# A change to a kernel

A Trainium2 kernel in raw Bass. Each change is traced through the code before it is run; then its result is given, and at the end why.

## The inputs

From the reference program:

~~~python
kernel_name = 'mk_adaln_ffn_d2_seqx_r4_01d0be'
~~~

The reference program's inputs, by name, type and shape:

~~~text
x: float32 [16, 256, 256]
cond_1024: float32 [16, 256]
L0_cond_W: float32 [256, 512]
L0_cond_b: float32 [256]
L0_cond_alpha: float32 [256]
L0_ffn_gate_w: float32 [256, 8]
L0_ffn_gate_b: float32 [8]
L0_ffn_w1: float32 [8, 256, 1024]
L0_ffn_b1: float32 [8, 1024]
L0_ffn_w2: float32 [8, 1024, 256]
L0_ffn_b2: float32 [8, 256]
L1_cond_router_w: float32 [8, 256]
L1_cond_router_t_w: float32 [8, 256]
L1_cond_router_bias: float32 [8]
L1_cond_sw1: float32 [512, 256]
L1_cond_sw3: float32 [512, 256]
L1_cond_sw2: float32 [256, 512]
L1_cond_rw1: float32 [8, 128, 256]
L1_cond_rw2: float32 [8, 256, 128]
L1_ffn_w1: float32 [1024, 256]
L1_ffn_b1: float32 [1024]
L1_ffn_w2: float32 [256, 1024]
L1_ffn_b2: float32 [256]
~~~

## The kernel

This version passes the check below. Parts that the changes do not touch are left out, as marked.

~~~python
from contextlib import ExitStack
import concourse.bass as bass
from concourse import mybir
P = 128
BATCH, STEPS, D = 16, 256, 256
N = BATCH * STEPS
TILES = N // P
STEPS_PER_TILE = P // BATCH
DC = D // P
E = 8
F = 1024
FC = F // P
HS = 512
HSC = HS // P
GT = 4
GROUPS = TILES // GT
GN = GT * P
RING = 4
ADDED = GROUPS // 2
# ... lines 20 to 49 left out
AX = mybir.AxisListType
F32 = mybir.dt.float32
F16 = mybir.dt.float16
# ... lines 53 to 55 left out
U8 = mybir.dt.uint8
# ... lines 57 to 59 left out
STEP_GROUPS = (range(0, 2), range(2, 4), range(4, 8))
STEPS_M = len(STEP_GROUPS)
HALF_STEP = 2 * GT
# ... lines 63 to 66 left out
ROW_BUFS = 4
# ... lines 68 to 71 left out
DEFERRED = 4
def unit_order():
    order = []
    outputs = lambda g: [(g, 2 * HSC + q) for q in range(GT)]
# ... lines 76 to 81 left out
    for n in range(0, len(tail), 2):
        order += tail[n:n + 2] + rest[n:n + 2]
    return order + rest[len(tail):]
ORDER = unit_order()
UNIT = dict(enumerate(ORDER))
TAIL_UNIT = ORDER.index((GROUPS - 1, 2))
LAST_PART = ORDER.index((GROUPS - 1, 2 * HSC - 1)) + 1
def output_unit(g, q):
    return ORDER.index((g, 2 * HSC + q))
# ... lines 91 to 96 stand in the diff
C_SLOT_TILE = 0
C_BASE = C_SLOT_TILE + SLOT_TILES
C_FLOOR = C_BASE + E
# ... lines 100 to 102 left out
C_TOKEN = C_LANE + 1
# ... lines 104 to 106 left out
def build_program(nc, zT, xn, h0T, WT, b_row, alphaT, gate_wT, gate_b, w1T, b1T, w2T, b2, rwT, rtwT, rbias,
                  sw1T, sw3T, sw2T, rw1T, rw2T, fw1n, fb1T, fw2n, fb2, const, pads_d, rows_d, results_d, mrows_d, mresults_d, rweights_d, out):
    ctx = ExitStack()
    with ctx:
        def sb(name, shape, dt):
            return ctx.enter_context(nc.sbuf_tensor(name, shape, dt))
        def sem(name):
            return ctx.enter_context(nc.semaphore(name))
        ps = ctx.enter_context(nc.psum_tensor("ps", [P, 8, 512], F32))
# ... lines 116 to 123 left out
        def carve(a):
            at = [0]
            def part(n, dt=F32):
                size = n if dt == F32 else n // 2
                piece = a[:, at[0]:at[0] + size]
                at[0] += size
                assert at[0] <= a.shape[-1], at
                return piece if dt == F32 else piece.bitcast(dt)
            return part
        part = carve(area)
        x1 = part(TILES * D).rearrange("p (j d) -> p j d", d=D)
        y = part(TILES * D).rearrange("p (j d) -> p j d", d=D)
# ... lines 136 to 148 stand in the diff
        rs2 = vs[:, 1, 0:D]
        diag = vs[:, 2, 0:DC * P].rearrange("p (c n) -> p c n", c=DC)
        part_ = carve(y[:, TILES - GT:].rearrange("p q d -> p (q d)"))
# ... lines 152 to 154 left out
        bq2 = part(D)
        r_m1, r_k1, r_half = (part(STEP_TILES).rearrange("p (t a) -> p t a", a=1) for n in range(3))
        r_gate, slot_m = (part(2 * STEP_TILES).rearrange("p (k t a) -> p k t a", k=2, a=1) for n in range(2))
        work = sb("work", [P, 9216], F32)
        part = carve(work[:])
# ... lines 160 to 169 left out
        part = carve(work[:])
# ... lines 171 to 184 left out
        zero_rows = work[:, zero_at:zero_at + ROW].rearrange("p (q n) -> p q n", q=SQ)
        hrow = work[:, hrow_at:].bitcast(F16).rearrange("p (t n) -> p t n", t=HELD * RING)
        hrow_out = work[:, hrow_at:].rearrange("p (t n) -> p t n", t=HELD * RING)
# ... lines 188 to 190 left out
        part = carve(lane[:])
        xT = part(2 * 2 * DC * ST, F16).rearrange("p (b s k n) -> p b s k n", b=2, s=2, k=DC)
# ... lines 193 to 200 stand in the diff
        obuf_flat = part(2 * SQ * D)
        obuf = obuf_flat.rearrange("p (b q d) -> p b q d", b=2, q=SQ)
        stage_flat = stage[:].rearrange("p b n -> p (b n)")
        part = carve(stage_flat)
        mw_words = part(ROW_BUFS * 512).rearrange("p (b n) -> p b n", b=ROW_BUFS)
        mrow = xsn_flat[:, 0:ROW_BUFS * SQ * MROW].rearrange("p (b q n) -> p b q n", b=ROW_BUFS, q=SQ)
        part = carve(obuf_flat)
        mxT = part(2 * 2 * DC * ST, F16).rearrange("p (b s k n) -> p b s k n", b=2, s=2, k=DC)
        wq_words = wq_flat.bitcast(F32)
        part = carve(wq_words[:, 1024:])
        mw = mw_words.bitcast(F16)
# ... lines 212 to 214 left out
        hid_words = hid.rearrange("p s f n -> p (s f n)").bitcast(F32)
        part = carve(hid_words)
        mout = part(TILE_BUFS * SQ * D).rearrange("p (b q d) -> p b q d", b=TILE_BUFS, q=SQ)
# ... lines 218 to 223 stand in the diff
        h0 = sb("h0", [P, DC, BATCH], F32)
        alpha = sb("alpha", [P, DC], F32)
# ... lines 226 to 250 left out
        place = sb("place", [P, LATE, 1], F32)
# ... lines 252 to 257 left out
        inv = sb("inv", [P, 2], F32)
        sw = sb("sw", [P, FC + DC], F32)
        swr = sb("swr", [P, FC + DC], F32)
# ... lines 261 to 266 stand in the diff
        hmax = sb("hmax", [P, FC], F32)
        rtw = sb("rtw", [P, DC, E], F32)
        rw = sb("rw", [P, DC, E], F32)
        rw_s = sb("rw_s", [P, 2, DC, E], F16)
# ... lines 271 to 289 left out
        identb = sb("identb", [P, P], BF16)
# ... lines 291 to 333 left out
        bq2_in = sem("bq2_in")
# ... lines 335 to 348 left out
        out_done = sem("out_done")
# ... lines 350 to 386 left out
        bq_ready = sem("bq_ready")
# ... lines 388 to 393 left out
        wt_cp = sem("wt_cp")
        yq_m = sem("yq_m")
        yq_n = sem("yq_n")
        yq_p = sem("yq_p")
        inv_ready = sem("inv_ready")
        mx_ps = sem("mx_ps")
        x_out = sem("x_out")
        xb_ready = sem("xb_ready")
        last_out = sem("last_out")
# ... lines 403 to 408 stand in the diff
        hb_qd = sem("hb_qd")
        ob_ps = sem("ob_ps")
        ob_s = sem("ob_s")
        ob = sem("ob")
        count = {"v": 0}
        def link(dve, ins):
            count["v"] += 1
            ins.then_inc(vchain, 1)
            dve.wait_ge(vchain, count["v"])
        CH = 1024 // STEPS_PER_TILE
        def w_chunk(i, s, part):
            c, n = s // STEPS_PER_TILE, s % STEPS_PER_TILE
            at = 1024 * (c % 2) + CH * n
# ... lines 422 to 426 left out
        def route_op(dve, b, n):
            wide = [P, RING, E]
# ... lines 429 to 440 left out
            elif n in (1, 7):
                dve.tensor_reduce(m1[:], sel[:], AX.X, ALU.max).then_inc(route_step, 1)
            elif n in (2, 8):
                dve.tensor_tensor(t8[:, 0], sel[:], m1[:].broadcast_to(wide), ALU.is_equal).then_inc(route_step, 1)
            elif n in (3, 9):
                dve.tensor_tensor(t8[:, 0], t8[:, 0], pr, ALU.mult).then_inc(route_step, 1)
            elif n in (4, 10):
                dve.tensor_reduce(k1[:], t8[:, 0], AX.X, ALU.max).then_inc(route_step, 1)
# ... lines 449 to 464 left out
            elif n == 15:
                dve.tensor_reduce(slot[:], t8[:], AX.X, ALU.add).then_inc(route_step, 1)
            elif n == 16:
                dve.tensor_tensor(base[:], RANKS[:, RING * E:], base[:], ALU.add).then_inc(route_step, 1)
            else:
                if b >= HELD:
                    dve.wait_ge(row_out[b % HELD], 2 * RING * 16 * (b // HELD))
                at = RING * (b % HELD)
# ... lines 473 to 485 left out
        def early_table_op(dve, n, t, base):
# ... lines 487 to 494 left out
            elif n == 1:
                dve.tensor_scalar(full[:], full[:], MAGIC, MAGIC, ALU.add, ALU.subtract).then_inc(step, 1)
# ... lines 497 to 502 left out
            elif n == 5:
                dve.tensor_reduce(now[:, 0], past[:, 0:K, 0:E], AX.X, ALU.add).then_inc(step, 1)
            elif n == 6:
                dve.tensor_tensor(past[:, 0:K, 0:E], past[:, 0:K, 0:E], jumps(K, E), ALU.mult).then_inc(step, 1)
            elif n == 7:
                dve.tensor_reduce(now[:, 1], past[:, 0:K, 0:E], AX.X, ALU.add).then_inc(step, 1)
# ... lines 509 to 515 left out
        def late_table_op(dve, n, t):
            step, ready, experts, rooms = t
            now = tile_f[:, :, EARLY:]
            whole, half = place[:, 0:LATE_WHOLE], place[:, LATE_WHOLE:]
# ... lines 520 to 554 left out
            elif n == 15:
                ins = dve.tensor_tensor(jump[:], seg_at[:, 1:], seg_at[:, 0:SEGS], ALU.subtract)
# ... lines 557 to 560 left out
            elif n == 18:
                ins = dve.scalar_tensor_tensor(whole, number(LATE_WHOLE), pairs[:, 0:1], number(LATE_WHOLE), ALU.min, ALU.add)
            elif n == 19:
                ins = dve.tensor_scalar(half, number(HALF_TILES), pairs[:, 1:2], None, ALU.add)
            elif n == 20:
                ins = dve.tensor_tensor(*past_ends(LATE, seg_ends[:], place[:]), ALU.is_le)
            elif n == 21:
                ins = dve.tensor_reduce(now[:, 0], past[:], AX.X, ALU.add)
            elif n == 22:
                ins = dve.scalar_tensor_tensor(now[:, 0], past[:, :, E - 1:E], -float(E), now[:, 0], ALU.mult, ALU.add)
            elif n == 23:
                ins = dve.tensor_tensor(past[:], past[:], jumps(LATE, SEGS), ALU.mult)
            elif n == 24:
                ins = dve.tensor_reduce(now[:, 1], past[:], AX.X, ALU.add)
            elif n == 25:
                ins = dve.scalar_tensor_tensor(now[:, 1], now[:, 1], seg_at[:, 0:1], place[:], ALU.add, ALU.add)
# ... lines 577 to 583 left out
        def is_tile(n, k):
            return isinstance(n, int) and n == k
# ... lines 586 to 589 left out
        def stored_by(n):
            return 16 * sum(blocks_of(k) for k in range(n % 2, n + 1, 2))
        def psh(b):
            return ps[:, b].bitcast(F16)
        def unit_bank(v):
            return 4 + v % 4 if v < TILES_FROM else 5 + v % 3
# ... lines 596 to 603 stand in the diff
            pe.wait_ge(mw_used, 11)
            for k in range(DC):
                for c in range(FC):
                    last = pe.transpose(psb(3 + k)[:, c * P:(c + 1) * P],
                                        wq_n[:, 0, c * D + k * P:c * D + (k + 1) * P], identb[:])
# ... lines 609 to 641 left out
        def hid_of(g):
            if g <= DEFERRED:
                return hid1
            at = 2 * (g - DEFERRED - 1)
# ... lines 646 to 650 left out
        def mixture_pe(pe):
# ... lines 652 to 657 left out
            def transposes(g):
                rows_ = xrow[g // 4][:, g % 4].bitcast(F16)
                for s in range(2):
                    if g:
                        pe.wait_ge(xs_T, 2 * g - 1 + s)
                    for h in range(2):
                        pe.wait_ge(xn_lo if s else xn_hi, 2 * g + h + 1)
                        for k in range(DC):
                            for q in range(2 * h, 2 * h + 2):
                                last = pe.transpose(psh(s)[:, k * GN + q * P:k * GN + (q + 1) * P],
                                                    rows_[:, q, s * D + k * P:s * D + (k + 1) * P], identh[:])
                    last.then_inc(in_T, 1)
            def router(g):
# ... lines 671 to 674 left out
                for q in range(GT):
                    at = (GT * (g - STEP_GROUPS[m][0]) + q) * E
# ... lines 677 to 716 left out
            def units(a, b):
# ... lines 718 to 743 left out
            def tile_transposes(n):
# ... lines 745 to 747 left out
                rows_, wide = mrow[:, n % ROW_BUFS].bitcast(F16), P * blocks_of(n)
# ... lines 749 to 786 left out
        def mixture_act(act):
            def input_hi(g):
                for i in (2 * g, 2 * g + 1):
                    h = slice(2 * (i % 2), 2 * (i % 2) + 2)
                    act.wait_ge(x_in[i % 4], 16 * (i // 4) + 16)
                    act.activation(xrow[g // 4][:, g % 4, h].bitcast(F16)[:, :, 0:D], x1[:, 2 * i:2 * i + 2], ACT.Copy,
                                   scale=A_SCALE).then_inc(xn_hi, 1)
# ... lines 794 to 887 left out
        def mix_route_op(dve, m, n):
# ... lines 889 to 969 left out
            else:
                at = first_tile(m)
                ins = dve.tensor_copy(mslot_of[:, :, at:at + T].rearrange("p k (j a) -> p k j a", a=1), slot_m[:, :, 0:T])
            ins.then_inc(router_step, 1)
        def mixture_dve(dve):
# ... lines 975 to 1013 left out
            def units(a, b):
# ... lines 1015 to 1068 left out
            def tile_lo(n):
                wide = P * blocks_of(n)
                dve.wait_ge(mhi, n + 1)
                dve.scalar_tensor_tensor(mhid[:, n % 2, 1, 0:wide], mv[:, n % 2, 0:wide], V_SCALE, mhid[:, n % 2, 0, 0:wide],
                                         ALU.mult, ALU.subtract).then_inc(mlo, 1)
            def tile_out(n):
# ... lines 1075 to 1079 left out
                dve.tensor_tensor(mout[:, b, 0:q], ps[:, 3 + n % 2, 0:q * D].rearrange("p (q d) -> p q d", q=q),
                                  mgate[:, n % GATE_BUFS, 0:q].broadcast_to([P, q, D]), ALU.mult).then_inc(mout_set, 1)
# ... lines 1082 to 1091 left out
            def combine(g):
# ... lines 1093 to 1096 left out
                dve.tensor_tensor_reduce(yg, yg, routed[b][:, :, 1], scale=1.0, scalar=-FAR, op0=ALU.add, op1=ALU.max,
                                         accum_out=ymax[:, g:g + 1]).then_inc(combined, 1)
            tile_out(SLOT_TILES - 1)
            for v in range(TAIL_UNIT, UNITS * GROUPS):
                shared(v)
                if UNIT[v] == (GROUPS - 1, 5):
                    combine(0)
                if v == LAST_PART:
# ... lines 1105 to 1220 stand in the diff
            link(dve, dve.tensor_scalar(b, b, MAGIC, MAGIC, ALU.add, ALU.subtract))
            return dve.tensor_tensor(b, b, scale, ALU.mult)
# ... lines 1223 to 1246 stand in the diff
            link(dve, dve.tensor_tensor(hmax[:], hmax[:], fb1[:], ALU.add))
            dve.tensor_reduce(pmax[:, 1:2], hmax[:], AX.X, ALU.max).then_inc(mx_in, 1)
            dve.wait_ge(mx_ps, 2)
            link(dve, dve.tensor_reduce(gmax[:, 1:2], ps[:, 7, 0:P], AX.X, ALU.max))
# ... lines 1251 to 1301 stand in the diff
                pool.wait_ge(router_step, MIX_OPS * (step_of(g) + 1))
                pool.wait_ge(xn_lo, 2 * g + 2)
                pool.wait_ge(tok_set, 1 + g // 4)
                for k in range(2):
                    for q in range(GT):
                        at = GT * g + q
                        pool.indirect_dma_start(out=rows_flat, in_=xrow[g // 4][:, g % 4, q], in_offset=None,
                                                out_offset=bass.IndirectOffsetOnAxis(ap=mslot_of[:, k, at:at + 1], axis=0))\
                            .then_inc(moved[g // 2], 16)
            for n in range(SLOT_TILES):
# ... lines 1312 to 1314 left out
                for q in range(blocks_of(n)):
                    pool.indirect_dma_start(out=mresults_d, in_=mout[:, b, q], in_offset=None,
                                            out_offset=bass.IndirectOffsetOnAxis(ap=mdest[:, n % GATE_BUFS, q], axis=0))\
                        .then_inc(mstored[b], 16)
        def ffn_pool(pool):
            pool.wait_ge(lo1, HSC * GROUPS)
# ... lines 1321 to 1334 stand in the diff
                tile(n, n // 2, n % 2)
            with eng.Fori(0, LOOPED // 2) as i:
# ... lines 1337 to 1352 left out
        def experts_pe(pe):
            pe.wait_ge(w_lo, STEPS)
            pe.wait_ge(table_ready, 1)
            def tile(n, m, p):
# ... lines 1357 to 1360 left out
                wide, xrows = P * blocks_of(n), rows_T(n, p)
# ... lines 1362 to 1384 left out
        def experts_act(act):
            def tile(n, m, p):
                for f in range(FC):
# ... lines 1388 to 1392 left out
                    wide = P * blocks_of(n)
                    act.activation(v4[:, f % 4, 0:wide], ps[:, f % 4, 0:wide], ACT.Relu, bias=b1_now[:, p, f:f + 1],
                                   scale=A_SCALE / W_SCALE).then_inc(l1_v, 1)
            slot_tiles(act, tile)
        def all_rows_out(eng, batches):
            for b in range(batches - HELD, batches):
                eng.wait_ge(row_out[b % HELD], 2 * RING * 16 * (b // HELD + 1))
        def split_piece(dve, c):
# ... lines 1401 to 1405 left out
            src = stage[:, c % 2]
            if c < 3:
                hi, lo = (shw[:, s, 1024 * c:1024 * (c + 1)] for s in range(2))
            elif c < 5:
                hi, lo = (rws[:, :, D * s + P * (c - 3):D * s + P * (c - 2)] for s in range(2))
                src = src.rearrange("p (e h) -> p e h", e=E)
            else:
                hi, lo = (rws[:, 4 * (c - 5):4 * (c - 4), 2 * D + D * s:3 * D + D * s] for s in range(2))
                src = src.rearrange("p (e d) -> p e d", d=D)
            link(dve, dve.tensor_scalar(hi, src, W_SCALE, None, ALU.mult))
            dve.scalar_tensor_tensor(lo, src, W_SCALE, hi, ALU.mult, ALU.subtract).then_inc(mw_used, 1)
# ... lines 1417 to 1438 left out
        def experts_dve(dve):
# ... lines 1440 to 1449 left out
            def tile(n, m, p):
                if not is_tile(n, 0):
                    results(n - 1, m - 1 + p, 1 - p)
                for f in range(FC):
# ... lines 1454 to 1456 left out
                    wide = P * blocks_of(n)
# ... lines 1458 to 1481 left out
                if isinstance(n, int):
                    at = n - FIRST_JOB
# ... lines 1484 to 1496 left out
        def rows_to_scatter(pool, b):
            pool.wait_ge(route_step, ROUTE_OPS * (b + 1))
            pool.wait_ge(row_cp, 2 * RING * (b + 1))
            half = slice(RING * (b % HELD), RING * (b % HELD) + RING)
            if b >= HELD:
                pool.wait_ge(row_out[b % HELD], 2 * RING * 16 * (b // HELD))
            at = C_TOKEN + RING * b
# ... lines 1504 to 1576 left out
        block = ctx.enter_context(nc.Block())
        @block.sync
        def _(sp):
            def load_w(i, j):
                src = (w1T, w2T)[j // 2][bass.ds(i, 1)].rearrange("a p n -> p (a n)")
# ... lines 1582 to 1628 left out
            def bias(e, p):
# ... lines 1630 to 1646 left out
            def tile(n, m, p):
# ... lines 1648 to 1652 left out
                first, last = is_tile(n, 0), is_tile(n, SLOT_TILES - 1)
# ... lines 1654 to 1656 left out
                if more:
                    ahead = room(n + 2)
# ... lines 1659 to 1666 left out
                if isinstance(n, int) and FIRST_JOB <= n < JOBS:
                    at = n - FIRST_JOB
# ... lines 1669 to 1674 left out
            sp.dma_start(bq2, fb2.broadcast_to([P, D])).then_inc(bq2_in, 16)
            def load_x1(i):
                half = slice(2 * i, 2 * i + 2)
# ... lines 1678 to 1687 left out
            for g in range(ADDED):
                sp.dma_start(out[:, GT * g:GT * g + GT], x1[:, GT * g:GT * g + GT]).then_inc(x_out, 16)
            def pad_rows_out():
                rows_flat = mrows_d.rearrange("r s n -> (r s) n")
                sp.wait_ge(ends_ready, 1)
                for e in range(E):
                    end = sp.value_load(mends[0:1, e:e + 1], min_val=0, max_val=ROOMS * ST - ST)
                    sp.dma_start(rows_flat[bass.ds(end, ST)], pads_d[e]).then_inc(padded, 16)
            def load_rows_of(n):
# ... lines 1697 to 1710 left out
                src = mrows_d.rearrange("r (q p) n -> (r q) p n", q=SQ)[bass.ds(r, blocks)]
                if by_dma(n):
                    sp.dma_start(mtail[:, b // 2, 0:blocks], src[:, :, D:].rearrange("q p n -> p q n"))\
                      .then_inc(mtail_in[b // 2], 16)
                    sp.dma_start_transpose(mixT(n)[1].rearrange("p s k n -> p (s k) n"),
                                           src.rearrange("q p n -> (q p) n")[:, 0:D].bitcast(F16)).then_inc(mrow_in[b], 16)
                else:
                    sp.dma_start(mrow[:, b, 0:blocks], src.rearrange("q p n -> p q n")).then_inc(mrow_in[b], 16)
            def load_weights_of(n):
# ... lines 1720 to 1723 left out
                sp.dma_start(mw_words[:, b], rweights_d[bass.ds(e, 1)].rearrange("a p n -> p (a n)")).then_inc(mw_ready[b], 16)
# ... lines 1725 to 1739 left out
            for g in range(GROUPS):
                b = g % ROUTED_BUFS
                if g >= ROUTED_BUFS:
                    sp.wait_ge(combined, g - ROUTED_BUFS + 1)
# ... lines 1744 to 1752 stand in the diff
            pool.memset(b_mat, 0.0).then_inc(const0, 1)
            pool.memset(hring[:, 1], 0.0).then_inc(const0, 1)
# ... lines 1755 to 1763 left out
            pool.tensor_copy(identb[:], ident[:]).then_inc(idents, 1)
# ... lines 1765 to 1780 left out
        def _(act):
# ... lines 1782 to 1786 left out
            def weight_hi(i, s):
                if s % STEPS_PER_TILE == 0:
                    act.wait_ge(piece_in[s // STEPS_PER_TILE % 2], 32 * i + 16 * (s // (2 * STEPS_PER_TILE)) + 16)
                act.activation(w_chunk(i, s, 0), w_raw(s), ACT.Copy, scale=W_SCALE).then_inc(w_hi, 1)
            def step(i, s, last_tile=False):
                j, c = s // STEPS_PER_TILE, (s % STEPS_PER_TILE) * BATCH
                act.wait_ge(pre_ready, 32 * i + s + 1)
                act.activation(gate[:, :, :, 1], ps[:, 2 * (j % 2):2 * (j % 2) + 2, c:c + BATCH], ACT.Tanh,
                               scale=0.5 / PRE_SCALE).then_inc(gate_ready, 1)
# ... lines 1796 to 1800 left out
                act.activation(h32, u[:, :, :, 1], ACT.Tanh, scale=0.5).then_inc(h32_ready, 1)
# ... lines 1802 to 1812 left out
            def spread(j):
                act.activation(zs[:, j % 2].rearrange("p s c b v -> p c s b v")[:, :, :, :, 0],
                               z[:, j % RING].rearrange("p c (s b) -> p c s b", b=BATCH), ACT.Copy).then_inc(zs_ready, 1)
# ... lines 1816 to 1829 left out
        def _(dve):
# ... lines 1831 to 1837 left out
            dve.scalar_tensor_tensor(wh_lo, wst[:, 0:2], W_SCALE, wh_hi, ALU.mult, ALU.subtract).then_inc(prep, 1)
# ... lines 1839 to 1845 left out
            dve.tensor_tensor(h_lo, h0[:], h_hi, ALU.subtract).then_inc(lo_ready, 1)
# ... lines 1847 to 1898 left out
        def _(pe):
# ... lines 1900 to 1913 left out
            def logits(half, t):
                at = t % RING * E
# ... lines 1916 to 1920 left out
            def step(i, s, last_tile=False):
                j, c = s // STEPS_PER_TILE, (s % STEPS_PER_TILE) * BATCH
                half, b = j % 2, 2 * (j % 2)
# ... lines 1924 to 1932 left out
                for m in range(DC):
                    for k in range(DC):
                        last = pe.matmul(ps[:, b + m, c:c + BATCH], wh_hi[:, k, m * P:(m + 1) * P],
                                         hring[:, prev, 1, k, pc:pc + BATCH], start=False, stop=(k == DC - 1),
                                         skip_group_check=True)
# ... lines 1938 to 2032 left out
~~~

## The check

Each version is built for the chip and then run in the instruction-level simulator with its race detector on. The run must end, and the outputs must be finite and agree with the reference within bounds. A version can fail by a data race, a semaphore race, a deadlock, NaN or inf, wrong values, a read of memory that it has not written, or a refusal by the build. The simulator fills memory that was never written with NaN and refuses most reads of bytes that still belong to an earlier tile.

## Change 1, to the kernel above

~~~diff
--- before.py
+++ after.py
@@ -91,6 +91,30 @@
 def tile_units(n):
     upto = lambda n: TILES_FROM + min(2 * n, 8 + (TAIL_UNIT - TILES_FROM - 8) * n // SLOT_TILES)
     return range(upto(n), upto(n + 1))
+BY_POSITION = (0, 2, 1, 3, 4, 6, 5, 7)
+POSITION = {g: p for p, g in enumerate(BY_POSITION)}
+BLOCKS = ((0, 2), (1, 3), (4, 6), (5,), (7,))
+HELD_SUMS = (0, None, 1, None, None)
+OUT_BANK = (4, 4, 4, 4, 6)
+ROUND16 = 1024.0
+def sum_units():
+    order = [(0, 0), (0, 1)]
+    for f in range(2, FC):
+        order += [(0, f), (1, f - 2)]
+    order += [(2, 0), (1, FC - 2), (2, 1), (1, FC - 1)]
+    for f in range(2, FC):
+        order += [(2, f), (3, f - 2)]
+    return order + [(3, FC - 2), (3, FC - 1)]
+def is_held(n):
+    return n % 2 == 0
+SUM_UNITS = sum_units()
+TRANSPOSES_AT = {0: 2, 1: 3, 8: 4, 10: 5, 12: 6, 14: 7}
+QUANTISED_HERE = 4
+QUANTISED_AT = {2: 5, 4: 6, 6: 7}
+def held_upto(u):
+    return sum(is_held(n) for n, f in SUM_UNITS[:u])
+def halves_upto(i):
+    return sum(2 * len(b) for b in BLOCKS[:i])
 MIX_SCALE = W_SCALE * A_SCALE
 V_SCALE = 4.0
 OUT_SCALE = W_SCALE * V_SCALE
@@ -136,13 +160,13 @@
         late = part(GROUPS * 2 * DC * GN, F16)
         xs = late.rearrange("p (g s k n) -> p g s k n", g=GROUPS, s=2, k=DC)
         yqT = late[:, 0:DC * N].bitcast(BF16).rearrange("p (k n) -> p k n", k=DC)
-        vq_flat = late[:, DC * N:6 * DC * FC * P].bitcast(U8)
-        vq = vq_flat.rearrange("p (g f n) -> p g f n", g=2, f=FC)
-        y8 = vq_flat.rearrange("p (g n) -> p g n", g=GROUPS)
-        hq1_flat = late[:, 6 * DC * FC * P:]
+        yq16 = late[:, DC * N:].rearrange("p (g n) -> p g n", g=GROUPS)
+        yq = late[:, DC * N:].bitcast(BF16).rearrange("p (g n) -> p g n", g=GROUPS)
+        y_flat = y.rearrange("p j d -> p (j d)")
+        V16 = [y_flat[:, a:a + 4096].bitcast(F16).rearrange("p (f n) -> p f n", f=FC) for a in (0, 4096)]
+        V = [y_flat[:, a:a + 4096].bitcast(BF16).rearrange("p (f n) -> p f n", f=FC) for a in (0, 4096)]
         hid1 = part(2 * HSC * GN, F16).rearrange("p (s c n) -> p s c n", s=2, c=HSC)
         xsn_flat = part(GROUPS // 2 * GT * MROW)
-        yqn = xsn_flat.bitcast(BF16)
         vs_flat = part(3 * GN)
         vs = vs_flat.rearrange("p (b n) -> p b n", b=3)
         h0rep = vs[:, 0, 0:DC * P].rearrange("p (c n) -> p c n", c=DC)
@@ -193,8 +217,6 @@
         w1qT = part(DC * F, BF16).rearrange("p (k f) -> p k f", k=DC)
         w2qT = xT.rearrange("p b s k n -> p (b s k n)").bitcast(BF16).rearrange("p (f d) -> p f d", f=FC)
         hid = part(2 * FC * ST, F16).rearrange("p (s f n) -> p s f n", s=2, f=FC)
-        hq = [a.bitcast(BF16).rearrange("p (f n) -> p f n", f=FC)
-              for a in (hid.rearrange("p s f n -> p (s f n)"), hq1_flat)]
         v_flat = part(4 * ST)
         v4 = v_flat.rearrange("p (b n) -> p b n", b=4)
         v32 = v_flat.rearrange("p (b n) -> p b n", b=2)
@@ -218,6 +240,11 @@
         mhid = part(2 * 2 * ST, F16).rearrange("p (b s n) -> p b s n", b=2, s=2)
         routed = [a.rearrange("p (q k d) -> p q k d", q=GT, k=2)
                   for a in (xsn_flat[:, 0:2 * GT * D], xsn_flat[:, 2 * GT * D:4 * GT * D], stage_flat, wq_words, hid_words)]
+        hid1_words = hid1.rearrange("p s c n -> p (s c n)").bitcast(F32)
+        held_sums = [[work[:, 1024 * f:1024 * (f + 1)] for f in range(FC)],
+                     [a[:, 1024 * n:1024 * (n + 1)] for a, count in ((stage_flat, 2), (hid1_words, 2), (xsn_flat, 4))
+                      for n in range(count)]]
+        late_out = work[:, 0:4 * GT * D].rearrange("p (g q d) -> p g q d", g=GROUPS - ADDED, q=GT)
         xg_tail = sb("xg_tail", [P, 2, SQ, 2], F32)
         xg_dest = xg_tail[:, :, :, 1]
         ones = sb("ones", [P, P], F32)
@@ -261,6 +288,7 @@
         fb1 = sb("fb1", [P, FC], F32)
         sc1 = sb("sc1", [P, FC], F32)
         imax = sb("imax", [P, FC, 4], F32)
+        round16 = sb("round16", [P, 1], F32)
         ymax = sb("ymax", [P, GROUPS], F32)
         pmax = sb("pmax", [P, 2], F32)
         gmax = sb("gmax", [P, 2], F32)
@@ -403,6 +431,7 @@
         yq_ps = sem("yq_ps")
         yq_T = sem("yq_T")
         ia_ps = sem("ia_ps")
+        ia_held = sem("ia_held")
         ia_mx = sem("ia_mx")
         hb_ps = sem("hb_ps")
         hb_h = sem("hb_h")
@@ -596,8 +625,6 @@
         LAST_IN_4 = max(v for v in range(TILES_FROM) if unit_bank(v) == 4)
         def same_bank(v):
             return max((u for u in range(max(v - 4, 0), v) if unit_bank(u) == unit_bank(v)), default=None)
-        def is_last(g):
-            return isinstance(g, int) and g == GROUPS - 1
         def psb(b, n=1):
             return ps[:, b:b + n].rearrange("p b n -> p (b n)").bitcast(BF16)
         def weights_transposed(pe):
@@ -1105,116 +1132,149 @@
                     combine(1)
             for g in range(2, GROUPS):
                 combine(g)
-        def ffn_groups(eng, group):
-            for g in range(GROUPS):
-                group(g, g % 2)
-        def wait_rounded(eng, g, f):
-            eng.wait_ge(hb_qd, FC * g + f + 1)
+        def first_quantised(p):
+            return yq[:, p].rearrange("p (q d) -> p q d", d=D)
+        def banks(u):
+            return ps[:, 2 * (u % 3):2 * (u % 3) + 2].rearrange("p b n -> p (b n)")
+        def ahead(i, f):
+            if HELD_SUMS[i] is not None:
+                return []
+            width, todo = len(BLOCKS[i]), []
+            if i == 1 and f + 2 < FC:
+                todo = [(1, f + 2)]
+            elif i == 3:
+                todo = [(3, f + 4) if f + 4 < FC else (4, f - 4)]
+            elif i == 4 and f + 4 < FC:
+                todo = [(4, f + 4)]
+            return todo
         def ffn_pe(pe):
             pe.wait_ge(first_read, 2 * HSC * GROUPS)
             pe.wait_ge(out_read, GT * GROUPS)
-            def transposes(g):
-                if g < 2:
-                    pe.wait_ge(yq_n, g + 1)
+            def transposes(p):
+                if p < QUANTISED_HERE:
+                    pe.wait_ge(yq_n, p + 1)
                 else:
-                    pe.wait_ge(yq_p, g - 1)
-                    pe.wait_ge(yq_T, g - 1)
+                    pe.wait_ge(yq_p, p - QUANTISED_HERE + 1)
+                if p >= 2:
+                    pe.wait_ge(yq_T, p - 1)
                 for k in range(DC):
                     for q in range(GT):
-                        at = (g % 2) * GT * D + q * D + k * P
-                        last = pe.transpose(psb(5 + g % 2)[:, k * GN + q * P:k * GN + (q + 1) * P], yqn[:, at:at + P],
-                                            identb[:])
+                        last = pe.transpose(psb(6 + p % 2)[:, k * GN + q * P:k * GN + (q + 1) * P],
+                                            first_quantised(p)[:, q, k * P:(k + 1) * P], identb[:])
                 last.then_inc(yq_ps, 1)
-            def row_max(n):
-                pe.wait_ge(yq_T, 2 * n + 1)
-                for f in range(FC):
-                    if FC * n + f >= 2:
-                        pe.wait_ge(ia_mx, FC * n + f - 1)
-                    for m in range(2):
-                        if f == 0 and m == 1:
-                            pe.wait_ge(yq_T, 2 * n + 2)
-                        for k in range(DC):
-                            last = pe.matmul(ps[:, 2 * (f % 2) + m], w1qT[:, k, f * P:(f + 1) * P],
-                                             yqT[:, k, (2 * n + m) * GN:(2 * n + m + 1) * GN],
-                                             start=(k == 0), stop=(k == DC - 1))
-                    last.then_inc(ia_ps, 1)
-                    if f in (2, 5) and 2 * n + 2 + f // 5 < GROUPS:
-                        transposes(2 * n + 2 + f // 5)
+            def sums(u):
+                n, f = SUM_UNITS[u]
+                if u == 2:
+                    pe.wait_ge(wt_cp, 5)
+                if u >= 3:
+                    if is_held(SUM_UNITS[u - 3][0]):
+                        pe.wait_ge(ia_held, held_upto(u - 2))
+                    else:
+                        pe.wait_ge(ia_mx, u - 2)
+                for m in range(2):
+                    if f == 0:
+                        pe.wait_ge(yq_T, 2 * n + m + 1)
+                    for k in range(DC):
+                        last = pe.matmul(ps[:, 2 * (u % 3) + m], w1qT[:, k, f * P:(f + 1) * P],
+                                         yqT[:, k, (2 * n + m) * GN:(2 * n + m + 1) * GN],
+                                         start=(k == 0), stop=(k == DC - 1))
+                last.then_inc(ia_ps, 1)
             def largest(k):
                 pe.wait_ge(mx_in, k + 1)
                 pe.matmul(ps[:, 7, 0:P], pmax[:, k:k + 1].broadcast_to([P, P]), ident[:], start=True, stop=True)\
                   .then_inc(mx_ps, 1)
-            largest(0)
-            for g in range(2):
-                transposes(g)
-            for n in range(GROUPS // 2):
-                row_max(n)
             pe.wait_ge(diag_ready, DC)
             for k in range(DC):
                 last = pe.matmul(ps[:, 4, k * P:(k + 1) * P], ones[:], diag[:, k], start=True, stop=True)
             last.then_inc(wt_ps, 1)
+            largest(0)
+            for p in range(2):
+                transposes(p)
+            for u in range(len(SUM_UNITS)):
+                sums(u)
+                if u in TRANSPOSES_AT:
+                    transposes(TRANSPOSES_AT[u])
+            hidden_users = {b: ("sums", len(SUM_UNITS) - 1 + b // 2) for b in range(4)}
+            out_users = {}
+            at = {"hidden": 0, "halves": 0}
+            def hidden(i, f):
+                width = len(BLOCKS[i])
+                first = at["hidden"] % 4
+                at["hidden"] += width
+                for b in range(first, first + width):
+                    kind, n = hidden_users[b]
+                    pe.wait_ge(ia_mx if kind == "sums" else hb_h, n)
+                    hidden_users[b] = ("block", FC * i + f + 1)
+                for m in range(width):
+                    p = POSITION[BLOCKS[i][m]]
+                    for k in range(DC):
+                        last = pe.matmul(ps[:, first + m], w1qT[:, k, f * P:(f + 1) * P],
+                                         yqT[:, k, GN * p:GN * (p + 1)], start=(k == 0), stop=(k == DC - 1))
+                last.then_inc(hb_ps, 1)
+            def output(i, f):
+                first, halves = OUT_BANK[i], 2 * len(BLOCKS[i])
+                pe.wait_ge(hb_qd, FC * i + f + 1)
+                for h in range(halves):
+                    if f == 0 and first + h in out_users:
+                        pe.wait_ge(ob_s, out_users[first + h])
+                    for q in (2 * h, 2 * h + 1):
+                        last = pe.matmul(ps[:, first + h, (q % 2) * D:(q % 2 + 1) * D],
+                                         V[i % 2][:, f, q * P:(q + 1) * P], w2qT[:, f], start=(f == 0 and q % 2 == 0),
+                                         stop=(f == FC - 1), skip_group_check=True)
+                    if f == FC - 1:
+                        last.then_inc(ob_ps, 1)
+                        at["halves"] += 1
+                        out_users[first + h] = at["halves"]
+            for f in range(2):
+                hidden(1, f)
             largest(1)
-            pe.wait_ge(ia_mx, FC * GROUPS // 2)
-            def hidden(g, f):
-                if not (is_tile(g, 0) and f < 4):
-                    pe.wait_ge(hb_h, FC * g + f - 3)
-                for k in range(DC):
-                    last = pe.matmul(ps[:, f % 4], w1qT[:, k, f * P:(f + 1) * P], yqT[:, k, bass.ds(GN * g, GN)],
-                                     start=(k == 0), stop=(k == DC - 1))
-                last.then_inc(hb_ps, 1)
-            def output(buf, f, q):
-                return pe.matmul(ps[:, 4 + 2 * buf + q // 2, (q % 2) * D:(q % 2 + 1) * D],
-                                 hq[buf][:, f, q * P:(q + 1) * P], w2qT[:, f], start=(f == 0 and q % 2 == 0),
-                                 stop=(f == FC - 1), skip_group_check=True)
-            def group(g, buf):
-                if not is_tile(g, 0) and not is_tile(g, 1):
-                    pe.wait_ge(ob_s, 2 * (g - 1))
-                if is_last(g):
-                    for half in range(2):
-                        for f in range(FC):
-                            if half == 0:
-                                wait_rounded(pe, g, f)
-                            for q in (2 * half, 2 * half + 1):
-                                last = output(buf, f, q)
-                        last.then_inc(ob_ps, 1)
-                else:
-                    for f in range(FC):
-                        hidden(g + 1, f)
-                        wait_rounded(pe, g, f)
-                        for q in range(GT):
-                            last = output(buf, f, q)
-                            if f == FC - 1 and q % 2:
-                                last.then_inc(ob_ps, 1)
-            for f in range(FC):
-                hidden(0, f)
-            ffn_groups(pe, group)
+            for i in range(len(BLOCKS)):
+                for f in range(FC):
+                    if i == 2 and f < 4:
+                        hidden(3, f)
+                    for a in ahead(i, f):
+                        hidden(*a)
+                    output(i, f)
         def ffn_act(act):
-            def transposed(g):
-                act.wait_ge(yq_ps, g + 1)
-                act.activation(yqT[:, :, g * GN:(g + 1) * GN], psb(5 + g % 2).rearrange("p (k n) -> p k n", k=DC),
+            def transposed(p):
+                act.wait_ge(yq_ps, p + 1)
+                act.activation(yqT[:, :, p * GN:(p + 1) * GN], psb(6 + p % 2).rearrange("p (k n) -> p k n", k=DC),
                                ACT.Copy).then_inc(yq_T, 1)
-            act.wait_ge(inv_ready, 1)
-            def quantised(g):
-                act.activation(y8[:, g], y[:, GT * g:GT * g + GT].rearrange("p q d -> p (q d)"), ACT.Relu,
-                               scale=inv[:, 0:1]).then_inc(yq_m, 1)
-            for g in range(GROUPS):
-                quantised(g)
-                if g == 1:
-                    transposed(0)
-                if g == 1 or g >= 3:
-                    transposed(g if g == 1 else g - 1)
-            transposed(GROUPS - 1)
             act.wait_ge(wt_ps, 5)
             act.activation(rs2, ps[:, 4, 0:D], ACT.Copy).then_inc(wt_cp, 1)
+            def quantised(p):
+                g = BY_POSITION[p]
+                act.activation(yq16[:, p], y[:, GT * g:GT * g + GT].rearrange("p q d -> p (q d)"), ACT.Relu,
+                               scale=inv[:, 0:1], bias=round16[:]).then_inc(yq_m, 1)
+            act.wait_ge(inv_ready, 1)
+            quantised(QUANTISED_HERE)
+            for p in range(2):
+                transposed(p)
+            for u, (n, f) in enumerate(SUM_UNITS):
+                if u in QUANTISED_AT:
+                    quantised(QUANTISED_AT[u])
+                if is_held(n):
+                    act.wait_ge(ia_ps, u + 1)
+                    act.activation(held_sums[n // 2][f], banks(u), ACT.Copy).then_inc(ia_held, 1)
+                if u in TRANSPOSES_AT:
+                    transposed(TRANSPOSES_AT[u])
             act.wait_ge(bq_ready, 2)
-            def group(g, buf):
+            at = {"hidden": 0, "units": 0}
+            for i in range(len(BLOCKS)):
+                width = len(BLOCKS[i])
                 for f in range(FC):
-                    act.wait_ge(hb_ps, FC * g + f + 1)
-                    if not is_tile(g, 0) and not is_tile(g, 1):
-                        wait_rounded(act, g - 2, f)
-                    act.activation(vq[:, buf, f], ps[:, f % 4], ACT.Relu, scale=sc1[:, f:f + 1],
+                    if HELD_SUMS[i] is None:
+                        first = at["hidden"] % 4
+                        at["hidden"] += width
+                        at["units"] += 1
+                        act.wait_ge(hb_ps, at["units"])
+                        src = ps[:, first:first + width].rearrange("p b n -> p (b n)")
+                    else:
+                        src = held_sums[HELD_SUMS[i]][f]
+                    if i >= 2 and f == 0:
+                        act.wait_ge(ob_ps, halves_upto(i - 1))
+                    act.activation(V16[i % 2][:, f, 0:width * GN], src, ACT.Relu, scale=sc1[:, f:f + 1],
                                    bias=fb1[:, f:f + 1]).then_inc(hb_h, 1)
-            ffn_groups(act, group)
         def round_bias(dve, b, scale, r):
             link(dve, dve.reciprocal(r, scale))
             link(dve, dve.tensor_tensor(b, b, r, ALU.mult))
@@ -1223,24 +1283,32 @@
         def ffn_dve(dve):
             dve.wait_ge(combined, GROUPS)
             dve.tensor_reduce(pmax[:, 0:1], ymax[:], AX.X, ALU.max).then_inc(mx_in, 1)
+            link(dve, dve.memset(round16[:], ROUND16))
             dve.wait_ge(mx_ps, 1)
             link(dve, dve.tensor_reduce(gmax[:, 0:1], ps[:, 7, 0:P], AX.X, ALU.max))
             link(dve, dve.tensor_scalar(gmax[:, 0:1], gmax[:, 0:1], 1.0 / 3.0, EPS_QUANT, ALU.mult, ALU.max))
             link(dve, dve.tensor_scalar(gmax[:, 0:1], gmax[:, 0:1], 1.0 / 255.0, None, ALU.mult))
             link(dve, dve.reciprocal(inv[:, 0:1], gmax[:, 0:1]))
             dve.tensor_scalar(inv[:, 0:1], inv[:, 0:1], 1.0 / 3.0, None, ALU.mult).then_inc(inv_ready, 1)
-            for g in range(2):
-                dve.wait_ge(yq_m, g + 1)
-                dve.tensor_copy(yqn[:, g * GT * D:(g + 1) * GT * D], y8[:, g]).then_inc(yq_n, 1)
+            dve.wait_ge(inv_ready, 1)
+            def quantised(p):
+                g = BY_POSITION[p]
+                link(dve, dve.tensor_scalar(yq16[:, p], y[:, GT * g:GT * g + GT].rearrange("p q d -> p (q d)"),
+                                            inv[:, 0:1], ROUND16, ALU.mult, ALU.add))
+                dve.tensor_scalar(yq[:, p], yq16[:, p], ROUND16, ROUND16, ALU.max, ALU.subtract).then_inc(yq_n, 1)
+            for p in range(QUANTISED_HERE):
+                quantised(p)
             link(dve, dve.tensor_scalar(sc1[:], sw[:, 0:FC], gmax[:, 0:1], None, ALU.mult))
             round_bias(dve, fb1[:], sc1[:], vs[:, 0, 0:FC]).then_inc(bq_ready, 1)
-            for n in range(GROUPS // 2):
-                for f in range(FC):
-                    dve.wait_ge(ia_ps, FC * n + f + 1)
-                    dve.tensor_reduce(imax[:, f, n:n + 1],
-                                      ps[:, 2 * (f % 2):2 * (f % 2) + 2].rearrange("p b n -> p (b n)"),
-                                      AX.X, ALU.max).then_inc(ia_mx, 1)
-            dve.wait_ge(ia_mx, FC * GROUPS // 2)
+            for u, (n, f) in enumerate(SUM_UNITS):
+                if is_held(n):
+                    dve.wait_ge(ia_held, held_upto(u + 1))
+                    src = held_sums[n // 2][f]
+                else:
+                    dve.wait_ge(ia_ps, u + 1)
+                    src = banks(u)
+                dve.tensor_reduce(imax[:, f, n:n + 1], src, AX.X, ALU.max).then_inc(ia_mx, 1)
+            dve.wait_ge(ia_mx, len(SUM_UNITS))
             dve.wait_ge(bq_ready, 1)
             link(dve, dve.tensor_reduce(hmax[:], imax[:], AX.X, ALU.max))
             link(dve, dve.tensor_tensor(hmax[:], hmax[:], sc1[:], ALU.mult))
@@ -1251,51 +1319,52 @@
             link(dve, dve.tensor_scalar(gmax[:, 1:2], gmax[:, 1:2], EPS_QUANT, 1.0 / 255.0, ALU.max, ALU.mult))
             link(dve, dve.reciprocal(inv[:, 1:2], gmax[:, 1:2]))
             link(dve, dve.tensor_scalar(sc1[:], sc1[:], inv[:, 1:2], None, ALU.mult))
-            dve.tensor_scalar(fb1[:], fb1[:], inv[:, 1:2], None, ALU.mult).then_inc(bq_ready, 1)
-            def outputs(g, buf, half, part):
-                xh = x1[:, bass.ds(GT * g + 2 * half, 2)]
-                wide = [P, 2, D]
-                stored_here = isinstance(g, int) and g >= ADDED
-                th = y[:, GT * g + 2 * half:GT * g + 2 * half + 2] if stored_here else xh
-                if part == 0:
-                    dve.wait_ge(ob_ps, 2 * g + half + 1)
-                    dve.tensor_tensor(th, ps[:, 4 + 2 * buf + half].rearrange("p (q d) -> p q d", q=2),
-                                      rs2.rearrange("p (a d) -> p a d", a=1).broadcast_to(wide), ALU.mult).then_inc(ob_s, 1)
+            dve.tensor_scalar(fb1[:], fb1[:], inv[:, 1:2], ROUND16, ALU.mult, ALU.add).then_inc(bq_ready, 1)
+            def hidden(i, f):
+                n = len(BLOCKS[i]) * GN
+                dve.wait_ge(hb_h, FC * i + f + 1)
+                dve.tensor_scalar(V[i % 2][:, f, 0:n], V16[i % 2][:, f, 0:n], ROUND16, ROUND16, ALU.max, ALU.subtract)\
+                   .then_inc(hb_qd, 1)
+            wide = [P, 2, D]
+            def place(i, h):
+                g, q = BLOCKS[i][h // 2], 2 * (h % 2)
+                xh = x1[:, GT * g + q:GT * g + q + 2]
+                return g, xh, xh if g < ADDED else late_out[:, g - ADDED, q:q + 2]
+            def scaled(i, h):
+                g, xh, th = place(i, h)
+                dve.wait_ge(ob_ps, halves_upto(i) + h + 1)
+                dve.tensor_tensor(th, ps[:, OUT_BANK[i] + h].rearrange("p (q d) -> p q d", q=2),
+                                  rs2.rearrange("p (a d) -> p a d", a=1).broadcast_to(wide), ALU.mult).then_inc(ob_s, 1)
+            def added(i, h):
+                g, xh, th = place(i, h)
+                dve.wait_ge(ob_s, halves_upto(i) + h + 1)
+                other = xh
+                if g < ADDED:
+                    other = bq2.rearrange("p (a d) -> p a d", a=1).broadcast_to(wide)
                 else:
-                    dve.wait_ge(ob_s, 2 * g + half + 1)
-                    other = xh if stored_here else bq2.rearrange("p (a d) -> p a d", a=1).broadcast_to(wide)
-                    if stored_here:
-                        dve.wait_ge(xb_ready, g - ADDED + 1)
-                    dve.tensor_tensor(th, th, other, ALU.add).then_inc(ob, 1)
-            def x_with_bias(g):
-                xg_ = x1[:, GT * g:GT * g + GT]
-                dve.tensor_tensor(xg_, xg_, bq2.rearrange("p (a d) -> p a d", a=1).broadcast_to([P, GT, D]), ALU.add)\
-                   .then_inc(xb_ready, 1)
-            def hidden(g, buf, between=None):
+                    dve.wait_ge(xb_ready, g - ADDED + 1)
+                dve.tensor_tensor(th, th, other, ALU.add).then_inc(ob, 1)
+            for f in range(FC):
+                hidden(0, f)
+                if f == 1:
+                    dve.wait_ge(wt_cp, 5)
+                    link(dve, dve.tensor_scalar(rs2, rs2, gmax[:, 1:2], None, ALU.mult))
+                    dve.wait_ge(bq2_in, 16)
+                    round_bias(dve, bq2, rs2, vs[:, 0, 0:D]).then_inc(bq_ready, 1)
+            dve.wait_ge(bq_ready, 3)
+            dve.wait_ge(x_out, 16 * ADDED)
+            for i in range(1, len(BLOCKS)):
+                halves = 2 * len(BLOCKS[i - 1])
                 for f in range(FC):
-                    if f == 0 and not is_tile(g, 0) and not is_tile(g, 1):
-                        dve.wait_ge(ob_ps, 2 * (g - 1))
-                    dve.wait_ge(hb_h, FC * g + f + 1)
-                    dve.tensor_copy(hq[buf][:, f], vq[:, buf, f]).then_inc(hb_qd, 1)
-                    if between and f % 2:
-                        outputs(*between, f // 4, f % 4 // 2)
-            def group(g, buf):
-                if not is_last(g):
-                    hidden(g + 1, 1 - buf, None if is_tile(g, 0) else (g - 1, 1 - buf))
-                    if is_tile(g, 0):
-                        dve.wait_ge(wt_cp, 5)
-                        link(dve, dve.tensor_scalar(rs2, rs2, gmax[:, 1:2], None, ALU.mult))
-                        dve.wait_ge(bq2_in, 16)
-                        round_bias(dve, bq2, rs2, vs[:, 0, 0:D]).then_inc(bq_ready, 1)
-                        dve.wait_ge(bq_ready, 3)
-                        dve.wait_ge(x_out, 16 * ADDED)
-                    elif g <= GROUPS - ADDED:
-                        x_with_bias(ADDED + g - 1)
-            hidden(0, 0)
-            ffn_groups(dve, group)
-            for g in (GROUPS - 2, GROUPS - 1):
-                for n in range(4):
-                    outputs(g, g % 2, n // 2, n % 2)
+                    if 2 * f < halves:
+                        scaled(i - 1, 2 * f)
+                        scaled(i - 1, 2 * f + 1)
+                    elif f - halves // 2 < halves:
+                        added(i - 1, f - halves // 2)
+                    hidden(i, f)
+            for h in range(2):
+                scaled(len(BLOCKS) - 1, h)
+                added(len(BLOCKS) - 1, h)
         def mixture_pool(pool):
             rows_flat = mrows_d.rearrange("r s n -> (r s) n")
             for g in range(GROUPS):
@@ -1321,14 +1390,20 @@
             for c in range(DC):
                 pool.tensor_scalar(diag[:, c], ident[:], sw[:, FC + c:FC + c + 1], None, ALU.mult)\
                     .then_inc(diag_ready, 1)
-            for g in range(2, GROUPS):
-                pool.wait_ge(yq_m, g + 1)
-                pool.wait_ge(yq_ps, g - 1)
-                pool.tensor_copy(yqn[:, (g % 2) * GT * D:(g % 2 + 1) * GT * D], y8[:, g]).then_inc(yq_p, 1)
+            for p in range(QUANTISED_HERE, GROUPS):
+                pool.wait_ge(yq_m, p - QUANTISED_HERE + 1)
+                pool.tensor_scalar(yq[:, p], yq16[:, p], ROUND16, ROUND16, ALU.max, ALU.subtract).then_inc(yq_p, 1)
+            pool.wait_ge(bq_ready, 3)
+            for g in range(ADDED, GROUPS):
+                xg_ = x1[:, GT * g:GT * g + GT]
+                pool.tensor_tensor(xg_, xg_, bq2.rearrange("p (a d) -> p a d", a=1).broadcast_to([P, GT, D]), ALU.add)\
+                    .then_inc(xb_ready, 1)
             pool.wait_ge(x_out, 16 * ADDED)
-            for g in range(ADDED):
-                pool.wait_ge(ob, 2 * g + 2)
-                pool.dma_start(out[:, GT * g:GT * g + GT], x1[:, GT * g:GT * g + GT], accum_op=ALU.add).then_inc(out_done, 16)
+            for i in range(2):
+                for m, g in enumerate(BLOCKS[i]):
+                    pool.wait_ge(ob, halves_upto(i) + 2 * m + 2)
+                    pool.dma_start(out[:, GT * g:GT * g + GT], x1[:, GT * g:GT * g + GT], accum_op=ALU.add)\
+                        .then_inc(out_done, 16)
             pool.wait_ge(out_done, 16 * ADDED)
         def slot_tiles(eng, tile):
             for n in range(JOBS):
@@ -1744,9 +1819,11 @@
                 src = mresults_d[2 * GN * g:2 * GN * (g + 1)].rearrange("(q p k) d -> p q (k d)", p=P, k=2)
                 sp.dma_start(routed[b].rearrange("p q k d -> p q (k d)"), src).then_inc(routed_in[b], 16)
             sp.wait_ge(x_out, 16 * ADDED)
-            for n in range(2 * ADDED, 2 * GROUPS):
-                sp.wait_ge(ob, n + 1)
-                sp.dma_start(out[:, 2 * n:2 * n + 2], y[:, 2 * n:2 * n + 2]).then_inc(last_out, 16)
+            for i in range(2, len(BLOCKS)):
+                for h in range(2 * len(BLOCKS[i])):
+                    g, q = BLOCKS[i][h // 2], 2 * (h % 2)
+                    sp.wait_ge(ob, halves_upto(i) + h + 1)
+                    sp.dma_start(out[:, GT * g + q:GT * g + q + 2], late_out[:, g - ADDED, q:q + 2]).then_inc(last_out, 16)
             sp.wait_ge(last_out, 32 * (GROUPS - ADDED))
         @block.gpsimd
         def _(pool):
~~~

### Trace

1. Hunks in order.
- Constants: `BY_POSITION`, `BLOCKS`, `HELD_SUMS`, `OUT_BANK`, `SUM_UNITS` (32 units), `TRANSPOSES_AT`, `QUANTISED_AT`.
- `yq16`/`yq` take the second half of `late`; `V16`/`V` are laid over `y`; `yqn`, `hq`, `vq` go.
- `held_sums` lie over `work`, `stage`, `hid1`, `xsn_flat`; `late_out` over `work[:, 0:4096]`; new `round16`, `ia_held`.
- `ffn_pe`: transposes move to banks 6/7, sums to banks 0-5, the diag matmul moves first, blocks use banks 0-3 (hidden) and 4-7 (outputs).
- `ffn_act`: `rs2` copy first, quantises positions 4-7, copies held sums.
- `ffn_dve`: quantises positions 0-3, reduces sums, scales and adds outputs.
- `ffn_pool`: rounds positions 4-7, adds `bq2` into `x1`; SP stores from `late_out`.

2. Shapes. N=4096, GROUPS=8, GN=512. `late` has 16384 F16; `yq16` is 8192 = 8×1024. `y_flat` has 8192 words; each `V` is 4096 words = 8×1024 halves. `work` has 9216 ≥ 8192 words. `xsn_flat` already holds `4*GT*D`=4096 words for `routed`. Each `stage[:, c]` takes 1024 words, `hid1` is 2048 words. Everything fits. GpSimd's new operands `yq`, `x1`, `bq2` are all SBUF. The count `wt_cp` 5 matches the existing DVE wait and the single ACT increment kept.

3. `SUM_UNITS`: u0,1=(0,0),(0,1); u2..13 alternate (0,f),(1,f-2); u14..17=(2,0),(1,6),(2,1),(1,7); u18..29 alternate (2,f),(3,f-2); u30,31=(3,6),(3,7). First uses of `yqT`: n=1 at u3 needs positions 2,3, transposed after u0,u1. n=2 at u14 needs 4,5 (after u8,u10). n=3 at u19 needs 6,7 (after u12,u14). `yq_T` increments in position order, so `2n+m+1` is reachable.

4. Bank reuse in sums: u waits on the reader of u-3, `ia_held ≥ held_upto(u-2)` (includes u-3) or `ia_mx ≥ u-2`. For u=3: `held_upto(1)`=1, the ACT copy of u0. For u=6: u3 is unheld, `ia_mx ≥ 4` is its reduce. u=2 writes bank 4 after `wt_cp ≥ 5`, the `rs2` copy. Closed.

5. Does the diag matmul, now first, run too early? It follows `first_read` and `out_read` waits and `diag_ready`. ACT writes `rs2` (`vs[:, 1]`) after `wt_ps ≥ 5`, hence after those waits. The mixture's last use of bank 4 and `vs` is left out.

6. Bank 7: `largest(0)` writes it, DVE reduces it, then quantises; `transposes(1)` waits `yq_n ≥ 2`, behind that linked reduce. `largest(1)` follows u19's wait `yq_T ≥ 8`, so ACT has read position 7. Block 0's output h=3 in bank 7 follows `hb_qd ≥ 1` ← `hb_h` ← `bq_ready ≥ 2` ← DVE's linked reduce of bank 7. Ordered.

7. Deadlock in the sum phase? PE `transposes(4)` needs `yq_p ≥ 1` ← `yq_m ≥ 1`, done by ACT at the start. `quantised(5..7)` come at ACT u=2,4,6, before PE u=10,12,14. ACT `transposed` at key u waits on a PE transpose issued right after `sums(u)`, whose waits concern ACT work at ≤ u-3 and transposes at earlier keys. No cycle. ACT's `round16` read follows `inv_ready`, after the linked memset.

8. `V16[0]` over `y` groups 0-3, `V16[1]` over groups 4-7: ACT writes after `bq_ready ≥ 2`, which follows all sums, all transposes, all `yq_n`/`yq_p`, hence all reads of `y`. Reuse at i≥2: `ob_ps ≥ halves_upto(i-1)` gives 4, 8, 12 for i=2,3,4, the last outputs of block i-2; the Trainium skill, "TensorE: Matmul & The Clock Gate", states matmuls finish in program order.

9. Hidden banks. PE order: (1,0)..(1,7) on banks 0-1/2-3, (3,0)..(3,7) on f%4, (4,0)..(4,7); 24 increments, matching ACT's `units` and `first` (counter 16 at block 3, 24 at block 4). First users: banks 0,1 wait `ia_mx ≥ 31` (u30, banks 0-1), banks 2,3 wait 32 (u31). `hidden(3,0)` waits `hb_h ≥ 15`, `(3,2)` 16: ACT block 1 needs only `hb_ps`. `hidden(3,4)` waits 25: ACT (3,0) needs `ob_ps ≥ 8`, already issued. No cycle. Block 0 outputs into banks 4,5 follow `bq_ready ≥ 2`, past `ia_mx ≥ 32`.

10. Output banks. Two groups share a bank with `start` only at f=0, q even; q odd finds bits cleared and overwrites, on disjoint columns, the idiom of the Trainium skill, "PSUM — Partial Sum Buffer". `out_users`: block 1 waits `ob_s` 1..4, block 2 5..8, block 3 (banks 4,5) 9,10, block 4 (banks 6,7) 11,12. DVE issues `scaled` 1,2 before `hidden(i,0)` and 3,4 before `hidden(i,1)`; PE `output(i,0)` needs `hb_qd` of (i,0) then 3,4. `scaled` needs only `ob_ps` of block i-1, `hidden(i,0)` needs ACT only. No cycle. `added` runs f=2..5 (four halves), f=1,2 (two).

11. `late_out` over `held_sums[0]` f=0..3: first written at `scaled(2,·)`, long after ACT's block 0 reads (`hb_h ≥ 8`). Closed.

12. `x1` groups 4-7: Pool writes after `bq_ready ≥ 3`; DVE waits `xb_ready ≥ g-3`. Groups 0-3: DVE overwrites after `x_out ≥ 64`; Pool's accumulating stores wait `ob` 2,4,6,8 for g=0,2,1,3; SP waits 9..16. `bq_ready` goes 1,2,3 from DVE alone.

13. Same-engine neighbours on DVE. `round_bias(dve, bq2, rs2, ...)` ends with `tensor_tensor(b, b, scale)` reading `rs2`; later only reads. Scratch `vs[:, 0]` was last used at a linked step. `quantised`: `inv` self-waited, `yq16` linked. `hidden` in place, after `hb_h`. `fb1` first write is waited by `bq_ready ≥ 1`.

14. Are the first writes into `yq16` and `held_sums` ordered after the mixture? `yq16` (former `xs`) follows `inv_ready`, as `y8` in the same region did, behind `combined ≥ 8` and `largest(0)` after PE's mixture work. ACT's `held_sums` writes follow `ia_ps`, also behind `combined ≥ 8`, so `routed` reads are finished. `diag` lies in `vs`, not overlapped. The full contents of `work` are left out.

15. Values. F16 has unit spacing in [1024, 2048), so adding 1024 rounds 0..255 to integers. With the bias, Relu passes values below 1024; `max(·,1024) - 1024` restores it. Very negative values: ACT clamps at 0; DVE's `y*inv+1024` would overflow F16 only below about -260× the maximum. Integers ≤255 are exact in BF16. Held sum n=0 is positions 0,1 = groups (0,2) = block 0; n=2 is groups (4,6) = block 2. `hidden` uses `POSITION`. `added` for g≥4 gives scaled + x1 + bias. Consistent.

16. Bank conflicts: DVE reads 4,5 while PE may write only after `ob_s`; ACT reads banks 0-3 or held-unit banks, DVE unheld ones, never the same pair at once by step 4.

17. Weighing. No printed line shows a race, cycle or wrong index. The riskiest new access is ACT writing `V16[i % 2]` over `y` and over the operand of block i-2, closed by `act.wait_ge(bq_ready, 2)` and `act.wait_ge(ob_ps, halves_upto(i - 1))`. Residual risk lies in the earlier diag matmul and `rs2` write against left-out mixture code. The forecast is a pass.

Verdict before the run: it passes the check (chance of passing: 72 in 100).

### Result

The version passed the check. It also gave the right result on a Trainium2 chip.

## Why change 1 passed

A near version failed with a data race:

~~~text
PsumBankConflict: PSUM bank conflict (core 0): Activation READ(ps) and the earlier DVE READ(ps) both use PSUM bank 0, partitions 0-31, and nothing orders them: the earlier instruction is DVE instruction #2685 and engine Activation is only synchronized with DVE instructions through #2675.
Prior Instruction I-13147 : DVE TensorReduce wait:S[ia_ps]>=1 out=[dt.float32@imax_set:[[32, 128], [1, 1]]] in=[dt.float32@ps_set:[[4096, 128], [1, 1024]]] op=AluOpType.max axis=AxisListType.X  update:S[ia_mx]++1
[cut]
~~~

From that version to this one:

~~~diff
--- before.py
+++ after.py
@@ -1168,7 +1168,8 @@
                     pe.wait_ge(wt_cp, 5)
                 if u >= 3:
-                    pe.wait_ge(ia_mx, u - 2)
                     if is_held(SUM_UNITS[u - 3][0]):
                         pe.wait_ge(ia_held, held_upto(u - 2))
+                    else:
+                        pe.wait_ge(ia_mx, u - 2)
                 for m in range(2):
                     if f == 0:
@@ -1301,6 +1302,11 @@
             round_bias(dve, fb1[:], sc1[:], vs[:, 0, 0:FC]).then_inc(bq_ready, 1)
             for u, (n, f) in enumerate(SUM_UNITS):
-                dve.wait_ge(ia_ps, u + 1)
-                dve.tensor_reduce(imax[:, f, n:n + 1], banks(u), AX.X, ALU.max).then_inc(ia_mx, 1)
+                if is_held(n):
+                    dve.wait_ge(ia_held, held_upto(u + 1))
+                    src = held_sums[n // 2][f]
+                else:
+                    dve.wait_ge(ia_ps, u + 1)
+                    src = banks(u)
+                dve.tensor_reduce(imax[:, f, n:n + 1], src, AX.X, ALU.max).then_inc(ia_mx, 1)
             dve.wait_ge(ia_mx, len(SUM_UNITS))
             dve.wait_ge(bq_ready, 1)
~~~

The tightest place is the sum phase, where ACT and DVE both need each held unit's result in `banks(u)`. The rule comes from the Trainium skill, "PSUM — Partial Sum Buffer": two engines on one bank and quadrant at once collide, even when both only read. The message agrees with it.

In the near version DVE reduced `banks(u)` for every unit after `dve.wait_ge(ia_ps, u + 1)`. ACT waits for the same count before copying a held unit. At u=0, unit (0,0), both were released by `ia_ps` ≥ 1 onto banks 0-1, with nothing between them. The message names the DVE side: `TensorReduce wait:S[ia_ps]>=1`, 1024 columns, bank 0. The ACT instruction is cut; in the printed code ACT's only read of bank 0 in the sum phase is `act.activation(held_sums[n // 2][f], banks(u), ACT.Copy)`.

The passing version gives each unit one PSUM reader. For the 16 held units DVE waits `dve.wait_ge(ia_held, held_upto(u + 1))` and reduces the SBUF copy, `src = held_sums[n // 2][f]`. For the other 16 it still reads `banks(u)`. That is safe because ACT copies only `if is_held(n)`, and `sums(u)` refills a bank pair only after the reader of unit u-3 has finished. Readers of successive units on one pair are therefore ordered through PE.

The trace in hindsight. Steps 4 and 16 decided it: one reader per unit, and PE waiting on that reader. Step 16 never quotes the deciding branch, `src = held_sums[n // 2][f]`, and step 17 ranked `V16` as riskiest instead.

Step 14: "as `y8` in the same region did" holds for half. `y8` covered `late` 8192 to 12288; `yq16` runs to 16384, over the old `hq1_flat`.

Step 16: "ACT reads banks 0-3 or held-unit banks" omits bank 4 (`rs2`) and banks 6/7 (`transposed`). Its "DVE reads 4,5" is too narrow as well: `scaled` also reads banks 6 and 7 for blocks 0, 1, 2 and 4, guarded by the same `ob_s` waits.

Steps 2 (`stage` size), 5 and 14 rested on left-out lines. The run found no race at the earlier diag matmul, the `rs2` write or `work`.

To carry over. When a change adds a second consumer (ACT copy, DVE reduce) of a matmul result in PSUM, check that the two do not both read the bank after the same producer count. If both would read one bank and quadrant, one has to be ordered after the other, or read the other's SBUF copy instead.
